# A change to a kernel

A Trainium2 kernel in Tile. Each change is traced through the code before it is run; then its result is given, and at the end why.

## The inputs

From the reference program:

~~~python
kernel_name = 'mk_prb_d1_jaxref_r4_f0e1e1'
~~~

The reference program's inputs, by name, type and shape:

~~~text
L0_attn_query: float32 [2, 2048, 256]
L0_attn_Wq: float32 [256, 256]
L0_attn_bq: float32 [256]
L0_attn_Wk: float32 [256, 256]
L0_attn_bk: float32 [256]
L0_attn_Wv: float32 [256, 256]
L0_attn_bv: float32 [256]
L0_attn_Wo: float32 [256, 256]
L0_attn_bo: float32 [256]
L0_attn_gq: float32 [256]
L0_attn_betaq: float32 [256]
L0_attn_gk: float32 [256]
L0_attn_betak: float32 [256]
L0_attn_gv: float32 [256]
L0_attn_betav: float32 [256]
L0_attn_go: float32 [256]
L0_attn_betao: float32 [256]
L0_attn_scale: float32 []
L0_ffn_router_w: float32 [8, 256]
L0_ffn_up_proj: float32 [8, 256, 512]
L0_ffn_down_proj: float32 [8, 256, 256]
~~~

## The kernel

This version passes the check below. Parts that the changes do not touch are left out, as marked.

~~~python
from contextlib import ExitStack
import numpy as np
import concourse.bass as bass
import concourse.tile as tile
from concourse import mybir
from concourse._compat import with_exitstack
F16 = mybir.dt.float16
F32 = mybir.dt.float32
F8 = mybir.dt.float8e4
F32R = mybir.dt.float32r
I32 = mybir.dt.int32
U8 = mybir.dt.uint8
AF = mybir.ActivationFunctionType
ALU = mybir.AluOpType
AX = mybir.AxisListType
PE = mybir.EngineType.PE
POOL = mybir.EngineType.Pool
SP = mybir.EngineType.SP
B, N, D = 2, 2048, 256
HEADS = 16
DH = D // HEADS
E = 8
P = 128
TB = 512
NT = TB // P
NBLK = N // TB
NM = N // P
KD = D // P
TOK = B * N
TILES = TOK // P
BLOCKS = TOK // TB
EPS = 1e-5
WQ = 3 * D + E
CAP = TOK + P
ROWS = E * CAP + P
ROW = D + 16
TO, GATE, MARK, END = D, D + 2, D + 4, D + 6
AHEAD = 7
NOWHERE = float(1 << 20)
FFN_TILES = 2 * TOK // P + E - 1
FIRST = 5
FULL = (2 * FIRST * TB - E * (P - 1) + P - 1) // P
STAGES = ((0, FULL), (FULL, FFN_TILES))
COVERED = FULL + (TOK // P + E - 1) - (TOK - E * (P - 1) + P - 1) // P
START = 8.0
PERIODS = ((NM + 1, 3.25), ((FIRST + 1) * NT, 6.3), (TILES, 7.6))
FFN_PERIOD = 2.4
BESIDE = 2
def timeline():
    s, t = [], START
    for end, period in PERIODS:
        while len(s) < end:
            s.append(t)
            t += period
    f, first = [], s[PERIODS[1][0]] + 2.0
    while len(f) < FFN_TILES:
        last = f[-1] if f else first
        f.append(last + (PERIODS[2][1] / BESIDE if last < t - 1 else FFN_PERIOD) if f else first)
    return s, f
S, F = timeline()
LAST_ROOT = F[0] - 0.5
NEAR = [-15, -8, -4, -2, -1, 0, 1, 2, 4, 8, 15]
def position_bias():
    d = np.abs(np.arange(N)[:, None] - np.arange(N)[None, :]).astype(np.float32)
    bias = np.maximum(np.ceil(np.log2(np.float32(N - 1) / (d + np.float32(1.0)))), 0.0)
    return bias + DH // 2
def shape_constants():
    bias = position_bias()
    tiles = bias.reshape(NM, P, NM, P)
    near = np.zeros((P, len(NEAR), P))
    for n, dist in enumerate(NEAR):
        m = max(0, -dist)
        near[:, n] = tiles[m, :, m + dist, :]
    far = np.zeros((P, 3, NM, N))
    for m in range(NM):
        for q in range(NM):
            if q - m in NEAR:
                continue
# ... lines 79 to 83 left out
            far[0, 2, m, q * P : (q + 1) * P] = d[-1]
            assert not d[1:-1].any()
    coarse = np.zeros((P, N // 2))
    form = np.zeros((P, P))
    for h in range(2):
        at = h * P // 2
# ... lines 90 to 98 left out
    parts = [
# ... lines 100 to 107 left out
        np.tile(np.arange(E, 0, -1), (P, NT)),
        np.tile(np.arange(E) * CAP, (P, 1)),
        np.tile(np.arange(FFN_TILES) * P, (P, 1)),
        np.tile(np.arange(FFN_TILES), (P, 1)),
    ]
    out = np.concatenate(parts, axis=1).astype(np.float16)
    assert (out.astype(np.float64) == np.concatenate(parts, axis=1)).all()
    return out, np.cumsum([0] + [a.shape[1] for a in parts])
CONSTS, CUTS = shape_constants()
def shape_numbers():
    p = np.arange(P)[:, None]
    to = p[:, :, None] + P * np.arange(TILES)[None, :, None] + TOK * np.array([1, 0])[None, None, :]
    return np.concatenate([np.eye(P), to.reshape(P, -1)], axis=1).astype(np.float32)
NUMBERS = shape_numbers()
def bias_rows():
    low = (np.arange(8) >= 4).astype(np.float32)[:, None]
    both = np.kron(np.tile(np.eye(4), (2, 1)), np.ones((1, P)))
    return np.concatenate([low, 1 - 2 * low, both * (1 - low), both], axis=1).astype(np.float16)
BIAS_PARTS = bias_rows()
@with_exitstack
# ... lines 128 to 141 left out
):
    nc = tc.nc
    class InOrder:
        def __init__(self, engine):
            self.engine = engine
        def __getattr__(self, name):
            call = getattr(self.engine, name)
            if not callable(call):
                return call
            return lambda *a, **k: tc.keep_in_program_order(call(*a, **k))
    act, dve, pe, pool, sync = (InOrder(e) for e in (nc.scalar, nc.vector, nc.tensor, nc.gpsimd, nc.sync))
    agenda = []
    def at(t, do, *args):
        agenda.append((t, len(agenda), do, args))
        return t
    cp = ctx.enter_context(tc.tile_pool(name="const", bufs=1))
    dr = ctx.enter_context(tc.tile_pool(name="dram", bufs=1, space=bass.MemoryType.DRAM))
    wk = ctx.enter_context(tc.tile_pool(name="work", bufs=2))
    weights_scope, qkv_scope, start_scope, early_scope = (ExitStack() for _ in range(4))
    wp = weights_scope.enter_context(tc.tile_pool(name="weights", bufs=1, side="right"))
    ps = ctx.enter_context(tc.tile_pool(name="ps", bufs=1, space=bass.MemoryType.PSUM))
    xp = qkv_scope.enter_context(tc.tile_pool(name="x", bufs=1, side="right"))
    sp = start_scope.enter_context(tc.tile_pool(name="start", bufs=1))
    BANKS = {"a": 3, "b": 2, "t": 2}
    def psum(name, kind="t", dtype=F32, cols=512):
        return ps.tile([P, cols], dtype, tag=kind, name=name, bufs=BANKS[kind])
    xs = dr.tile([ROWS, ROW], F32, tag="xs", name="xs")
    planes = dr.tile([2 * TOK, D], F32, tag="planes", name="planes")
    levels = dr.tile([1, 4 * D], F32, tag="levels", name="levels")
    def const(shape, dtype, name):
        return cp.tile(shape, dtype, tag=name, name=name)
    def passing(shape, dtype, name, pool=sp):
        return pool.tile(shape, dtype, tag=name, name=name)
    def tokens(t, i):
        return t[i // NBLK, (i % NBLK) * TB : (i % NBLK + 1) * TB, :].rearrange("(t p) d -> p t d", p=P)
    xb = {}
    def load_x(n):
        xb[n] = xp.tile([P, D], F32, tag="x", name=f"x{n}", bufs=AHEAD)
        b, m = divmod(n, NM)
        sync.dma_start(xb[n], x[b, m * P : (m + 1) * P, :])
    load_x(0)
# ... lines 183 to 188 left out
    for k in range(KD):
        sync.dma_start(w_raw[:, k, :], wqkv[k * P : (k + 1) * P, :])
    parts = passing([8, BIAS_PARTS.shape[1]], F16, "parts")
    pool.dma_start(parts, bias_parts)
    num = const([P, NUMBERS.shape[1]], F32, "num")
    sync.dma_start(num, numbers)
    gb = passing([P, 2, 8], F32, "gb")
    sync.dma_start(gb, vec[:, 4 * D :].rearrange("o (k p j) -> (o p) k j", k=2, p=P))
    for n in range(1, AHEAD):
        load_x(n)
    is_low, sign_high = parts[:, 0:1], parts[:, 1:2]
    pick, pick_both = parts[:, 2 : 2 + 4 * P], parts[:, 2 + 4 * P :]
    con = const([P, CONSTS.shape[1]], F16, "con")
    scale_sb = const([P, 1], F32, "scale_sb")
    wo_raw = passing([P, KD, D], F32, "wo_raw", xp)
    def later_loads():
        for lo, hi in ((CUTS[2], CUTS[-1]), (0, CUTS[2])):
            pool.dma_start(con[:, lo:hi], consts[:, lo:hi])
        pool.dma_start(wo_raw, wo.rearrange("(k p) f -> p k f", p=P))
        pool.dma_start(scale_sb, scale.broadcast_to([P, 1]))
    def c16(n):
        return con[:, CUTS[n] : CUTS[n + 1]]
    near = c16(0).rearrange("p (n c) -> p n c", c=P)
    coarse = c16(1)
    form = c16(2)
    heads, ident16, upper, ones16 = c16(3), c16(4), c16(5), c16(6)
    half = c16(7)[: 3 * NM, :]
    rank = c16(8).rearrange("p (t e) -> p t e", e=E)
    first_row, steps, tile_no = c16(9), c16(10), c16(11)
    ident, token = num[:, :P], num[:, P:].rearrange("p (n u) -> p n u", u=2)
    def filled(shape, value, name, dtype=F32):
        t = const(shape, dtype, name)
        pool.memset(t, value)
        return t
    eps = const([P, 1], F32, "eps")
    dve.memset(eps, EPS)
    root = const([P, 1], F32, "root")
    act.activation(root, eps, AF.Sqrt)
    minus_half = filled([P, 1], -0.5, "minus_half")
    halves = filled([P, NT], 0.5, "halves")
    eulers = filled([P, NT], float(np.e), "eulers")
    ones_f = filled([P, 2 * E], 1.0, "ones_f")
    bias_r, spread_r = const([8, D], F32R, "bias_r"), const([8, 4 * P], F32R, "spread_r")
    def add_bias(dst, norm, stop=False):
        pe.matmul(dst, spread_r[:, norm * P : (norm + 1) * P], bias_r, start=False, stop=stop)
    counts = [filled([P, 1, E], 0.0, f"counts{u}", F16) for u in range(2)]
    masks = [filled([P, NT - 1 + NT, E], 0.0, f"masks{u}", F16) for u in range(2)]
    signs = passing([8, D], F16, "signs")
    sign = {}
    def make_signs():
        dve.tensor_scalar(signs, small[:, 1, :], 0.0, 2.0, ALU.is_ge, ALU.mult)
        yield
        dve.tensor_scalar(signs, signs, -1.0, None, ALU.add)
        yield
        for u in range(2):
            ps = psum(f"signs{u}", "ab"[u])
            for n in (2 * u, 2 * u + 1):
                sign[n] = ps[:, n % 2 * D : (n % 2 + 1) * D]
                pe.matmul(sign[n], pick[:, n * P : (n + 1) * P], signs, start=n % 2 == 0, stop=n % 2 == 1)
        yield
        pool.tensor_copy(spread_r, pick_both)
        later_loads()
    def mean_of(src, name):
        junk = xp.tile([P, D], F16, tag="junk", name=f"{name}j", bufs=1)
        mean = xp.tile([P, 1], F32, tag="wmean", name=f"{name}m", bufs=8)
        act.activation(junk, src, AF.Copy, scale=1.0 / D, accum_out=mean)
        return mean
    def centred(src, mean, sgn):
        dve.scalar_tensor_tensor(src, src, mean, sgn, ALU.subtract, ALU.mult)
    def high(hi, src):
        act.copy(hi, src)
    def low(lo, hi, src):
        dve.tensor_tensor(lo, src, hi.bitcast(F32), ALU.subtract)
    wo_hi, wo_lo = const([P, KD, D], F32R, "wo_hi"), const([P, KD, D], F32R, "wo_lo")
    def output_weights(t):
        means = {}
        def first(k):
            means[k] = mean_of(wo_raw[:, k, :], f"wo{k}")
        for k in range(KD):
            at(t, first, k)
            at(t + 0.5, lambda k=k: centred(wo_raw[:, k, :], means[k], sign[3]))
        at(S[2], high, wo_hi, wo_raw)
        at(S[2] + 0.6, low, wo_lo, wo_hi, wo_raw)
    level = const([P, 4 * D], F32, "level")
    def make_levels():
        g, beta = gb[:, 0, :], gb[:, 1, :]
        sg, t8 = passing([P, 8], F32, "sg8"), passing([P, 8], F32, "t8")
        dve.tensor_scalar(sg, g, 0.0, 2.0, ALU.is_ge, ALU.mult)
        yield
        dve.tensor_scalar(sg, sg, -1.0, None, ALU.add)
        yield
        dve.tensor_scalar(beta, beta, -1.0, 1.0, ALU.mult, ALU.add)
# ... lines 281 to 283 left out
        yield
        dve.tensor_scalar(g, g, 1.2e-38, None, ALU.max)
        yield
        dve.reciprocal(g, g)
# ... lines 288 to 293 left out
        yield
    def load_levels():
        sync.dma_start(level, levels[0:1, :].broadcast_to([P, 4 * D]))
    def make_biases():
        b, g = small[:, 0, :], small[:, 1, :]
        b_hi, m8 = passing([8, D], F32, "b_hi"), passing([8, 1], F32, "m8")
# ... lines 300 to 310 left out
    def deviation(var, n, name, t, by_pool):
        s = wk.tile([P, n], F32, tag=f"s{n}", name=f"{name}c", bufs=4)
# ... lines 313 to 316 left out
        s0 = wk.tile([P, n], F32, tag=f"s0{n}", name=f"{name}a", bufs=4)
        r0 = wk.tile([P, n], F32, tag=f"r0{n}", name=f"{name}b", bufs=4)
# ... lines 319 to 323 left out
        ]
    def fire(dst, y, norm, s):
        dve.scalar_tensor_tensor(
            dst, level[:, norm * D : (norm + 1) * D], s, y, ALU.mult, ALU.is_le, saturate=False
        )
    def mean_square(dst, y, name):
        junk = wk.tile([P, D], F16, tag="sq", name=name, bufs=1)
        act.activation(junk, y, AF.Square, scale=1.0 / 16, accum_out=dst)
    up_hi, up_lo = (passing([P, E, KD, 2 * D], F32R, n, wp) for n in ("up_hi", "up_lo"))
    dn_hi, dn_lo = (passing([P, E, KD, D], F32R, n, wp) for n in ("dn_hi", "dn_lo"))
    def halved(g, what):
        of = slice(2 * g, 2 * g + 2)
        hi, lo, src = (up_hi, up_lo, up) if what == "up" else (dn_hi, dn_lo, down)
        hi, lo = (w[:, of, :, :].rearrange("p e k f -> p (e k) f") for w in (hi, lo))
        return hi, lo, src[of].rearrange("e (k p) f -> p (e k) f", p=P)
    def load_high(g, what):
        hi, _, src = halved(g, what)
        pool.dma_start(hi, src)
    def negate(g, what, part):
        hi, lo, _ = halved(g, what)
        n = 1 if what == "up" else 2
        of = slice(part * n, (part + 1) * n)
        act.activation(lo[:, of, :], hi[:, of, :].bitcast(F32), AF.Copy, scale=-1.0)
    def add_all(g, what):
        _, lo, src = halved(g, what)
        pool.dma_start(lo, src, accum_op=ALU.add)
    st = {}
# ... lines 351 to 353 left out
    xr, xT, yq, var_of, devs, spk, kv_sum = {}, {}, {}, {}, {}, {}, {}
    def statistics(n):
        i, t = divmod(n, NT)
        if t == 0:
            st[i] = {"mv": xp.tile([P, NT, 2], F32, tag="mvx", name=f"mvx{i}", bufs=2)}
        s6 = xp.tile([P, dve.BN_STATS_DIM], F32, tag="bn", name=f"bn{n}", bufs=4)
        dve.bn_stats(s6, xb[n])
        dve.bn_aggr(st[i]["mv"][:, t, :], s6)
    def norms(i, lo, hi, t, gap):
        c = hi - lo
        def begin():
            mv = st[i]["mv"][:, lo:hi, :]
            s, more = deviation(mv[:, :, 1], c, f"rx{i}_{lo}", t, t > LAST_ROOT)
            r = xp.tile([P, NT], F32, tag="rx", name=f"rx{i}_{lo}", bufs=2)
            off = xp.tile([P, NT], F32, tag="off", name=f"off{i}_{lo}", bufs=2)
            todo.extend(more)
            todo.append(lambda: dve.tensor_scalar(s, s, 0.5, None, ALU.mult))
            todo.append(lambda: dve.reciprocal(r[:, :c], s))
            todo.append(
                lambda: dve.scalar_tensor_tensor(off[:, :c], mv[:, :, 0], -1.0, r[:, :c], ALU.mult, ALU.mult)
            )
            for n in range(lo, hi):
                xr[i * NT + n] = r[:, n - lo : n - lo + 1], off[:, n - lo : n - lo + 1]
        todo = []
        at(t, begin)
        for m in range(6):
            t_end = at(t + 0.5 + gap * m, lambda: todo.pop(0)() if todo else None)
        return t_end
    def normed(n):
        i, t = divmod(n, NT)
        if t == 0:
            st[i]["rows"] = row_bufs[i % 3]
            st[i]["lg"] = xp.tile([P, NT, E], F32, tag="lg", name=f"lg{i}", bufs=2)
        r, off = xr.pop(n)
        act.activation(st[i]["rows"][:, t, :D], xb.pop(n), AF.Identity, scale=r, bias=off)
    def turn(parts, key, src, name):
        pt = psum(f"{name}p", cols=D)
        for k in range(KD):
            pe.transpose(pt[:, k * P : (k + 1) * P], src[:, k * P : (k + 1) * P], ident)
        parts[key] = [pt]
    def turn_high(parts, key, name):
        hi = wk.tile([P, D], F32R, tag="hi", name=f"{name}h", bufs=4)
        high(hi, parts[key][0])
        parts[key].append(hi)
    def turn_low(parts, key, name):
        pt, hi = parts[key]
        lo = wk.tile([P, D], F32R, tag="lo", name=f"{name}l", bufs=4)
        low(lo, hi, pt)
        parts[key] = hi, lo
    def project(n, second):
        a_hi, a_lo = xT[n]
        if second:
            y, c = psum(f"yb{n}", "b"), slice(2 * D, WQ)
            xT.pop(n)
        else:
            y, c = psum(f"ya{n}", "a"), slice(0, 2 * D)
        seq = []
        for k in range(KD):
# ... lines 412 to 417 left out
        else:
            for u in range(2):
                add_bias(y[:, u * D : (u + 1) * D], u, stop=u == 1)
        yq.setdefault(n, []).append(y)
    def squares(n, w):
        if w == 0:
            var_of[n] = wk.tile([P, 3], F32, tag="var", name=f"var{n}", bufs=4)
        var = var_of[n]
        y = yq[n][0][:, w * D : (w + 1) * D] if w < 2 else yq[n][1][:, :D]
        mean_square(var[:, w : w + 1], y, f"sq{n}_{w}")
    def logits(n):
        i, t = divmod(n, NT)
        dve.tensor_copy(st[i]["lg"][:, t, :], yq[n][1][:, D : D + E])
    def roots(n, t):
        devs[n] = deviation(var_of.pop(n), 3, f"dv{n}", t, t > LAST_ROOT)
    def spikes(n, w):
        b, m = divmod(n, NM)
        y = yq[n][0][:, w * D : (w + 1) * D] if w < 2 else yq[n][1][:, :D]
        if w == 0:
            dst = wk.tile([P, D], F16, tag="q", name=f"q{n}", bufs=2)
        elif w == 1:
            dst = wk.tile([P, D], F8, tag="k", name=f"k{n}", bufs=2)
        else:
            dst = v_sb[b][m]
        fire(dst, y, w, devs[n][0][:, w : w + 1])
        spk[n, w] = dst
    def turn_queries(n):
        pq = psum(f"pq{n}", dtype=F16, cols=D)
        q = spk.pop((n, 0))
        for ch in range(KD):
            c = slice(ch * P, (ch + 1) * P)
            pe.transpose(pq[:, c], q[:, c], ident16)
        spk[n, 0] = pq
    def queries(n):
        i, t = divmod(n, NT)
        b = n // NM
        act.activation(
            qT[b][i % NBLK][:, :, t * P : (t + 1) * P], spk.pop((n, 0)).rearrange("p (k c) -> p k c", k=KD),
            AF.Identity, bias=minus_half, saturate=False,
        )
    def keys_by_values(n):
        b, m = divmod(n, NM)
        if m == 0:
            kv_sum[b] = ps.tile([P, D], F32, tag="kv", name=f"kv{b}", bufs=1)
        k, v = spk.pop((n, 1)), spk.pop((n, 2))
        for ch in range(KD):
            c = slice(ch * P, (ch + 1) * P)
            pe.matmul(kv_sum[b][:, c], k[:, c], v[:, c], start=m == 0 and ch == 0, stop=False)
    def apart(ins, group="rows", late=False):
        tc.declare_no_dep(ins.ins, group=group, reason="every row has one writer")
        tc.add_to_no_dep_group(group, ins.ins)
        if late:
            tc.add_to_no_dep_group("late", ins.ins)
        tc.keep_in_program_order(ins)
    def small_tile(shape, name, i, dtype=F32):
        return wk.tile(shape, dtype, tag=name, name=f"{name}{i}")
    def route(i):
        s = st[i]
        lg, rows = s["lg"], s["rows"]
        def wide(a):
            return a.unsqueeze(2).broadcast_to([P, NT, E])
        mk = small_tile([P, 2, NT, E], "mk", i, F16)
        top = small_tile([P, 2, NT], "top", i)
        best = small_tile([P, 2, NT], "best", i)
        c = small_tile([P, NT, E], "c", i)
        src = lg
        for u in range(2):
            dve.tensor_reduce(top[:, u], src, AX.X, ALU.max)
            yield
            dve.tensor_tensor(c, src, wide(top[:, u]), ALU.is_equal)
            yield
            dve.tensor_tensor(c, c, rank, ALU.mult)
            yield
            dve.tensor_reduce(best[:, u], c, AX.X, ALU.max)
            yield
            dve.tensor_tensor(mk[:, u], rank, wide(best[:, u]), ALU.is_equal)
            yield
            if u == 0:
                rest = small_tile([P, NT, E], "rest", i)
                dve.scalar_tensor_tensor(rest, mk[:, 0], -3e38, lg, ALU.mult, ALU.add)
                src = rest
                yield
        gap, share = small_tile([P, NT], "gap", i), small_tile([P, NT], "share", i)
        dve.tensor_tensor(gap, top[:, 1], top[:, 0], ALU.subtract)
        pool.tensor_tensor(gap, eulers, gap, ALU.pow)
        m = masks[i % 2][:, NT - 1 :, :]
        dve.tensor_tensor(m, mk[:, 0], mk[:, 1], ALU.add)
        yield
        got = small_tile([P, E], "got", i)
        dve.tensor_reduce(got, m.rearrange("p t e -> p e t"), AX.X, ALU.add)
        was, now = counts[i % 2], counts[(i + 1) % 2]
        mx = masks[i % 2]
        pr = psum(f"pr{i}", cols=NT * E)
        pr3 = pr.rearrange("p (t e) -> p t e", e=E)
        pe.matmul(pr3, upper, m, start=True, stop=False)
        for back in range(1, NT):
            pe.matmul(pr3, ones16, mx[:, NT - 1 - back : 2 * NT - 1 - back, :], start=False, stop=False)
        pe.matmul(pr3, ones16, was.broadcast_to([P, NT, E]), start=False, stop=True)
        yield
        dve.tensor_copy(rows[:, :, TO : TO + 2], token[:, i * NT : (i + 1) * NT])
        dve.tensor_copy(rows[:, :, MARK : MARK + 2], best.rearrange("p u t -> p t u"))
        dve.tensor_tensor(now[:, 0, :], was[:, 0, :], got, ALU.add)
        yield
        dve.tensor_scalar(share, gap, 1.0, None, ALU.add)
        yield
        dve.reciprocal(share, share)
        dve.tensor_tensor(c, pr3, first_row.unsqueeze(1).broadcast_to([P, NT, E]), ALU.add)
        yield
        dve.tensor_copy(rows[:, :, GATE + 1], share)
        dve.tensor_tensor(rows[:, :, GATE], gap, share, ALU.mult)
        w = small_tile([P, 2, NT, E], "w", i)
        dve.tensor_tensor(w, mk, c.unsqueeze(1).broadcast_to([P, 2, NT, E]), ALU.mult)
        yield
        slot = wk.tile([P, 2, NT], I32, tag="slot", name=f"slot{i}", bufs=3)
        with nc.allow_low_precision("whole numbers below 2^24"):
            dve.tensor_reduce(slot, w, AX.X, ALU.add)
        for t in range(NT):
            for u in range(2):
                yield
                apart(
                    nc.gpsimd.indirect_dma_start(
                        out=xs,
                        out_offset=bass.IndirectOffsetOnAxis(ap=slot[:, u, t : t + 1], axis=0),
                        in_=rows[:, t, :],
                        in_offset=None,
                    ),
                    late=i >= FIRST,
                )
    plan = {}
    of_stage = {}
    taken, covered = const([P, E], F32, "taken"), const([P, E], F32, "covered")
    def tmp(shape, name, i, dtype=F32):
        return wk.tile(shape, dtype, tag=f"m{name}", name=f"m{name}{i}", bufs=1)
    def count(i):
        pc = psum(f"pc{i}", cols=E)
        pe.matmul(pc, ones16, counts[i % 2][:, 0, :], start=True, stop=True)
        n = const([P, E], F32, f"n{i}")
        dve.tensor_copy(n, pc)
        return n
    def full_tiles(dst, n, i):
        more = tmp([P, E, TOK // P], "more", i, F16)
        dve.tensor_tensor(
            more,
            n.unsqueeze(2).broadcast_to([P, E, TOK // P]),
            steps[:, : TOK // P].unsqueeze(1).broadcast_to([P, E, TOK // P]),
            ALU.is_gt,
        )
        yield
        dve.tensor_reduce(dst, more, AX.X, ALU.add)
    def cover():
        n = count(NBLK)
        yield
        yield from full_tiles(covered, n, "c")
    def pads():
        pad = const([P, ROW], F32, "pad")
        pool.memset(pad, 0.0)
        pool.memset(pad[:, TO : TO + 2], NOWHERE)
        apart(nc.gpsimd.dma_start(xs[E * CAP :, :], pad), late=True)
        ends = const([1, E], I32, "ends")
        dve.tensor_tensor(ends, counted[BLOCKS][0:1, :], first_row[0:1, :], ALU.add)
        yield
        _, ats = nc.values_load_multi_w_load_instructions(
# ... lines 580 to 588 left out
        tiles, final = hi - lo, stage == len(STAGES) - 1
# ... lines 590 to 668 left out
    sums, kv, sT, zb, pos, pws, vos = {}, {}, {}, {}, {}, {}, {}
    def tile_sums(b):
        pr = pos[b] = psum(f"psum{b}", cols=D)
        wide = P // 2 + 3 * NM
        for m in range(NM):
            pe.matmul(pr[:wide, :], form[:, NM - 1 - m : NM - 1 - m + wide], v_sb[b][m], start=m == 0, stop=m == NM - 1)
    def keep_sums(b):
        wide = P // 2 + 3 * NM
        sums[b] = wk.tile([wide, D], F16, tag="sums", name=f"sums{b}", bufs=1)
        act.copy(sums[b], pos.pop(b)[:wide, :])
    def halve_keys(b):
        for ch in range(KD):
            c = slice(ch * P, (ch + 1) * P)
            pe.matmul(kv_sum[b][:, c], half, sums[b][: 3 * NM, c], start=False, stop=ch == KD - 1)
    def keep_keys(b):
        kv[b] = wk.tile([P, KD, P], F16, tag="kvs", name=f"kvs{b}", bufs=1)
        for ch in range(KD):
            dve.scalar_tensor_tensor(
                kv[b][:, ch, :], kv_sum[b][:, ch * P : (ch + 1) * P], 2.0, heads, ALU.mult, ALU.mult
            )
    def mix(b, j, ch):
        c = slice(ch * P, (ch + 1) * P)
        po = pos[b, j, ch] = psum(f"po{b}_{j}_{ch}", "a")
        at = j // 2 * P // 2
        pe.matmul(
            po, sums[b][at : at + 3 * NM, c], coarse[at : at + 3 * NM, j % 2 * TB : (j % 2 + 1) * TB],
            start=True, stop=False,
        )
        for m in range(NM):
            q = j * NT
            while q < (j + 1) * NT:
                if q - m not in NEAR:
                    q += 1
                    continue
                end = q
                while end < (j + 1) * NT and end - m in NEAR:
                    end += 1
                n = NEAR.index(q - m)
# ... lines 707 to 713 left out
                    stop=False,
                )
                q = end
        pe.matmul(po, kv[b][:, ch, :], qT[b][j][:, ch, :], start=False, stop=True)
    def beyond(b, j, ch):
        sT[b, j, ch] = wk.tile([P, TB], F32R, tag="sT", name=f"sT{b}_{j}_{ch}", bufs=3)
        dve.tensor_scalar(sT[b, j, ch], pos.pop((b, j, ch)), scale_sb, 0.5, ALU.mult, ALU.is_ge)
    def outward(b, j, h):
        i = b * NBLK + j
        pw = pws[i, h] = psum(f"pw{i}_{h}", "a")
        for u in range(2):
            t = 2 * h + u
            dst = pw[:, u * D : (u + 1) * D]
            for ch in range(KD):
                s = sT[b, j, ch][:, t * P : (t + 1) * P]
                pe.matmul(dst, s, wo_hi[:, ch, :], start=u == 0 and ch == 0, stop=False)
                pe.matmul(dst, s, wo_lo[:, ch, :], start=False, stop=False)
            add_bias(dst, 3, stop=u == 1)
    def out_squares(i, h, u):
        if u == 0:
            vos[i, h] = wk.tile([P, 2], F32, tag="varo", name=f"varo{i}_{h}", bufs=4)
        mean_square(vos[i, h][:, u : u + 1], pws[i, h][:, u * D : (u + 1) * D], f"sqo{i}_{h}{u}")
    def out_roots(i, h):
        vos[i, h] = deviation(vos[i, h], 2, f"dvo{i}_{h}", 0, False)
    def reach(i, h, u):
        if h == 0 and u == 0:
            zb[i] = (cp if i < NBLK else pools["tail"]).tile([P, NT, D], F8, tag=f"z{i}", name=f"z{i}")
        fire(zb[i][:, 2 * h + u, :], pws[i, h][:, u * D : (u + 1) * D], 3, vos[i, h][0][:, u : u + 1])
    def attention(b, t, span, then=None):
        units = [("mix", 0, 0), ("mix", 0, 1)]
        for j in range(1, NBLK + 1):
            if j < NBLK:
                units.append(("mix", j, 0))
            units += [("out", j - 1, h) for h in range(2)]
            if j < NBLK:
                units.append(("mix", j, 1))
        at(t, tile_sums, b)
        at(t + 1.8, keep_sums, b)
        cost = {"mix": 1.75, "out": 1.1}
        total = sum(cost[u[0]] for u in units)
        at(t + 2.4, halve_keys, b)
        at(t + 2.8, keep_keys, b)
        t += 3.0
        for kind, j, c in units:
            if kind == "mix":
                at(t, mix, b, j, c)
                at(t + 1.9, beyond, b, j, c)
            else:
                i = b * NBLK + j
                at(t, outward, b, j, c)
                for u in range(2):
                    at(t + 0.7 + 0.5 * u, out_squares, i, c, u)
                at(t + 1.6, out_roots, i, c)
                for m in range(3):
                    at(t + 2.0 + 0.25 * m, lambda i=i, c=c: vos[i, c][1].pop(0)())
                for u in range(2):
                    at(t + 2.8 + 0.45 * u, reach, i, c, u)
                if b:
                    then(i, c, t + 3.8)
            t += cost[kind] / total * (span - 3.0)
        return t
    f, gT, hT = {}, {}, {}
    regs = {}
    pools = {}
    def spike_tiles(pool, b):
        v_sb[b] = [pool.tile([P, D], F8, tag=f"v{b}_{m}", name=f"v{b}_{m}") for m in range(NM)]
        qT[b] = [pool.tile([P, KD, TB], F8, tag=f"qT{b}_{j}", name=f"qT{b}_{j}") for j in range(NBLK)]
    v_sb, qT = {}, {}
    spike_tiles(cp, 1)
    def open_early():
        start_scope.close()
        spike_tiles(early_scope.enter_context(tc.tile_pool(name="early", bufs=1, reuse_waits="tile")), 0)
    def open_experts():
        early_scope.close()
        pools["experts"] = ctx.enter_context(tc.tile_pool(name="experts", bufs=2, reuse_waits="tile"))
    def ffn_load(n):
        xg = pools["experts"].tile([P, ROW], F32, tag="xg", name=f"xg{n}", bufs=5)
        row, mark = plan[n]
        r = nc.values_load(
            row, engines=[SP], min_val=0, max_val=E * CAP,
            skip_runtime_bounds_check_because="the row is clamped",
        )
        load = sync.dma_start(xg, xs[bass.ds(r, P), :]).ins
        tc.add_to_no_dep_group("rows", load)
        if n < FULL:
            tc.declare_no_dep(load, group="late", reason="the first stage's rows are full")
        f[n] = {"xg": xg, "mark": mark}
    def ffn_own(n):
        xg = f[n].pop("xg")
        f[n]["both"] = both = pools["experts"].tile([P, 2, 2], F32, tag="both", name=f"both{n}", bufs=8)
        dve.scalar_tensor_tensor(
            both, xg[:, MARK : MARK + 2].unsqueeze(1).broadcast_to([P, 2, 2]), f[n].pop("mark"),
            xg[:, TO : TO + 4].rearrange("p (w u) -> p w u", u=2), ALU.not_equal, ALU.mult,
        )
    def ffn_sum(n):
        f[n]["of"] = of = pools["experts"].tile([P, 2], F32, tag="of", name=f"of{n}", bufs=16)
        dve.tensor_reduce(of, f[n].pop("both"), AX.X, ALU.add)
    def ffn_dest(n):
        dest = f[n]["dest"] = pools["experts"].tile([P, 1], I32, tag="dest", name=f"dest{n}", bufs=16)
        dve.tensor_copy(dest, f[n]["of"][:, 0:1])
    def expert_of(n):
        if n not in regs:
            src, m, tiles = of_stage[n]
            hi = min(m + 8, tiles)
            _, vals = nc.values_load_multi_w_load_instructions(
                src[0:1, m:hi], engines=[PE], min_val=0, max_val=E - 1,
                skip_runtime_bounds_check_because="the expert is clamped",
            )
            regs.update({n + d: v for d, v in enumerate(vals)})
        return regs[n]
    def picked(w, e, k):
        return w[:, bass.ds(e, 1), k, :].rearrange("p a f -> p (a f)")
    def product(dst, parts, hi, lo, e):
        a_hi, a_lo = parts
        for k in range(KD):
            c = slice(k * P, (k + 1) * P)
            pe.matmul(dst, a_hi[:, c], picked(hi, e, k), start=k == 0, stop=False)
            pe.matmul(dst, a_hi[:, c], picked(lo, e, k), start=False, stop=False)
            pe.matmul(dst, a_lo[:, c], picked(hi, e, k), start=False, stop=k == KD - 1)
    def ffn_up(n):
        ph = f[n]["ph"] = psum(f"ph{n}", "a")
        product(ph, gT.pop(n), up_hi, up_lo, expert_of(n))
    def ffn_silu(n):
        hid = f[n]["hid"] = pools["experts"].tile([P, D], F32, tag="hid", name=f"hid{n}", bufs=2)
        act.activation(hid, f[n]["ph"][:, :D], AF.Silu)
    def ffn_times(n):
        hid = f[n]["hid"]
        dve.tensor_tensor(hid, hid, f[n].pop("ph")[:, D:], ALU.mult)
    def ffn_down(n):
        pd = f[n]["pd"] = psum(f"pd{n}", "b", cols=D)
        product(pd, hT.pop(n), dn_hi, dn_lo, expert_of(n))
    def ffn_share(n):
        y = f[n]["y"] = pools["experts"].tile([P, D], F32, tag="y", name=f"y{n}", bufs=5)
        act.activation(y, f[n].pop("pd"), AF.Copy, scale=f[n]["of"][:, 1:2])
    def ffn_store(n):
        g = f.pop(n)
        apart(
            nc.gpsimd.indirect_dma_start(
                out=planes,
                out_offset=bass.IndirectOffsetOnAxis(ap=g["dest"][:, 0:1], axis=0),
                in_=g["y"],
                in_offset=None,
                bounds_check=2 * TOK - 1,
                oob_is_err=False,
# ... lines 858 to 860 left out
    def experts(n):
        t = F[n]
        at(t - 8, ffn_load, n)
        at(t - 2.75, lambda: turn(gT, n, f[n]["xg"], f"gT{n}"))
        at(t - 2.4, turn_high, gT, n, f"gT{n}")
        at(t - 2.1, turn_low, gT, n, f"gT{n}")
        at(t - 1.4, ffn_own, n)
        at(t - 0.9, ffn_sum, n)
        at(t - 0.4, ffn_dest, n)
        at(t, ffn_up, n)
        at(t + 1.4, ffn_silu, n)
        at(t + 1.75, ffn_times, n)
        at(t + 3.6, lambda: turn(hT, n, f[n].pop("hid"), f"hT{n}"))
        at(t + 3.9, turn_high, hT, n, f"hT{n}")
        at(t + 4.2, turn_low, hT, n, f"hT{n}")
        at(t + 6.1, ffn_down, n)
        at(t + 6.9, ffn_share, n)
        at(t + 7.3, ffn_store, n)
    xz = {}
    def reload_x(i, pool):
        xz[i] = pool.tile([P, NT, D], F32, tag=f"xz{i}", name=f"xz{i}", bufs=1)
        sync.dma_start(xz[i], tokens(x, i))
    def gather(i, u):
        at = u * TOK + i * TB
        tc.add_to_no_dep_group(
            "planes",
            pool.dma_start(
                xz[i], planes[at : at + TB, :].rearrange("(t p) d -> p t d", p=P), accum_op=ALU.add
            ).ins,
        )
    def store(i):
        sync.dma_start(tokens(out, i), xz[i])
    def in_steps(t, gap, pieces, n=40):
        made = []
        def piece():
            if not made:
                made.append(pieces())
            next(made[0], None)
        def rest():
            for _ in made[0]:
                pass
        for m in range(n):
            at(t + m * gap, piece)
        return at(t + n * gap, rest)
    wq_hi, wq_lo = passing([P, KD, WQ], F32R, "wq_hi", xp), passing([P, KD, WQ], F32R, "wq_lo", xp)
    means = {}
    at(3.0, statistics, 0)
    normed_from = {0: norms(0, 0, 1, 3.3, 0.22)}
    signs_from = in_steps(3.05, 0.25, make_signs, 3)
    projected_from = [0, 0]
    for m, (k, n) in enumerate([(0, 0), (0, 1), (1, 0), (1, 1), (0, 2), (1, 2)]):
        src = w_raw[:, k, n * D : (n + 1) * D]
        def take_mean(k=k, n=n, src=src):
            means[k, n] = mean_of(src, f"w{k}{n}")
        t = 3.8 + m * 0.45 + n // 2 * 1.8
        at(t, take_mean)
        at(max(t + 0.5, signs_from), lambda k=k, n=n, src=src: centred(src, means[k, n], sign[n]))
        if n:
            c = slice(0, 2 * D) if n == 1 else slice(2 * D, WQ)
            hi, lo, src = wq_hi[:, k, c], wq_lo[:, k, c], w_raw[:, k, c]
            at(t + 1.0, high, hi, src)
            projected_from[n // 2] = at(t + 1.5, low, lo, hi, src)
    spikes_from = at(in_steps(5.4, 0.21, make_levels, 9), load_levels)
    projected_from[0] = max(projected_from[0], in_steps(3.8, 1.5, make_biases, 3))
    for n in range(1, NT):
        t = at(4.9 + 0.5 * n, statistics, n)
    normed_from.update({n: norms(0, 1, NT, t + 0.1, 0.22) for n in (1,)})
    for n in range(TILES):
        i, tt = divmod(n, NT)
        t = S[n]
        if n >= AHEAD:
            at(S[n - AHEAD] - 2.5, load_x, n)
        if i:
            at(S[i * NT] - 7.5 - 0.8 * (NT - 1 - tt), statistics, n)
            if tt == 0:
                normed_from[n] = norms(i, 0, NT, S[n] - 7.0, 0.3)
        normed_from.setdefault(n, normed_from.get(n - 1))
        when = at(max(t - 3.2, normed_from[n]), normed, n)
        when = at(max(t - 1.65, when), lambda n=n, i=i, tt=tt: turn(xT, n, st[i]["rows"][:, tt, :D], f"xT{n}"))
        when = at(max(t - 1.35, when), turn_high, xT, n, f"xT{n}")
        when = at(max(t - 1.0, when), turn_low, xT, n, f"xT{n}")
        t = at(max(t, when, projected_from[0]), project, n, False)
        at(max(t + 1.7, projected_from[1]), project, n, True)
        for w in range(3):
            at(t + (1.65, 2.0, 2.7)[w], squares, n, w)
        at(t + 2.75, logits, n)
        at(t + 3.1, roots, n, t + 3.1)
        for m in range(3):
            at(t + 3.4 + 0.25 * m, lambda n=n: devs[n][1].pop(0)() if devs[n][1] else None)
        for w in range(3):
            at(max(t + 4.2, spikes_from) + 0.45 * w, spikes, n, w)
        at(t + 5.3, turn_queries, n)
        at(t + 5.6, queries, n)
        at(t + 6.0, keys_by_values, n)
    for i in range(BLOCKS):
        in_steps(S[i * NT + NT - 1] + 4.0, 0.3, lambda i=i: route(i))
    output_weights(9.0)
    of = [(g, what) for g in range(E // 2) for what in ("up", "down")]
    t, gap = S[3], (S[FIRST * NT] - S[3]) / 24
    for m, o in enumerate(of):
        at(t - 8, load_high, *o)
        for part in range(4 if o[1] == "up" else 2):
            at(t, negate, *o, part)
            t += gap
        at(t, add_all, *o)
    end_of = {i: S[i * NT - 1] + 10.5 for i in (NBLK, FIRST, BLOCKS)}
    in_steps(end_of[NBLK], 0.3, cover)
    in_steps(end_of[FIRST], 0.35, lambda: tile_map(0))
    in_steps(end_of[BLOCKS], 0.35, lambda: tile_map(1))
    in_steps(end_of[BLOCKS] + 1.0, 1.0, pads)
    at(11, open_early)
    at(F[0] - 8.5, open_experts)
    for n in range(FFN_TILES):
        experts(n)
    def add_spikes(i, h):
        t = slice(2 * h, 2 * h + 2)
        dve.tensor_tensor(xz[i][:, t], xz[i][:, t], zb[i][:, t], ALU.add)
    def give(i, h, t):
        t = max(t, done + 18)
        at(t, add_spikes, i, h)
        if h:
            at(t + 0.7, store, i)
    attention(0, S[NM - 1] + 6.1, F[0] - 4 - (S[NM - 1] + 6.1))
    done = F[-1] + 1.3
    attention(1, done, 28.0, give)
    def open_again():
        qkv_scope.close()
        pools["again"] = (ctx.enter_context(tc.tile_pool(name="again", bufs=1, reuse_waits="tile")))
    def open_tail():
        weights_scope.close()
        pools["tail"] = (ctx.enter_context(tc.tile_pool(name="tail", bufs=1, side="right", reuse_waits="tile")))
    at(S[-1] + 45, open_again)
    for i in range(NBLK):
        t = F[COVERED] + 14 + 10 * i
        at(t - 6, lambda i=i: reload_x(i, pools["again"]))
        at(t, gather, i, 0)
        at(t + 7, gather, i, 1)
        at(t + 14, lambda i=i: pool.tensor_tensor(xz[i], xz[i], zb[i], ALU.add))
        at(t + 19, store, i)
    at(done + 6.5, open_tail)
    for i in range(NBLK, BLOCKS):
        at(done + 6.6, lambda i=i: reload_x(i, pools["tail"]))
        for u in range(2):
            at(done + 10 + 5 * u + 1.2 * (i - NBLK), gather, i, u)
    for _, _, do, args in sorted(agenda, key=lambda a: a[:2]):
        do(*args)
_IN_SHAPES = ["x", "wqkv", "wo", "vec", "scale", "up", "down", "consts", "numbers", "bias_parts"]
def kernel(**inputs):
    import concourse.bacc as bacc
    from concourse.bass_utils import run_bass_kernel_spmd
    def of(name):
        return np.asarray(inputs["L0_" + name])
    names = ["q", "k", "v", "o"]
    given = {
        "x": of("attn_query"),
        "wqkv": np.concatenate(
            [of(f"attn_W{n}").T for n in names[:3]] + [of("ffn_router_w").T], axis=1
        ),
        "wo": of("attn_Wo").T,
        "vec": np.concatenate(
            [of(f"attn_{kind}{n}") for kind in ("b", "g", "beta") for n in names]
        ).reshape(1, -1),
        "scale": of("attn_scale").reshape(1, 1),
        "up": of("ffn_up_proj"),
        "down": of("ffn_down_proj"),
        "consts": CONSTS,
        "numbers": NUMBERS,
        "bias_parts": BIAS_PARTS,
    }
    nc = bacc.Bacc("TRN2", target_bir_lowering=False, num_devices=1)
    arrays, args = {}, []
    for name in _IN_SHAPES:
        a = np.ascontiguousarray(given[name])
        arrays[f"in_{name}"] = a
        args.append(
            nc.dram_tensor(f"in_{name}", a.shape, mybir.dt.from_np(a.dtype), kind="ExternalInput").ap()
        )
    args.append(nc.dram_tensor("out_x", (B, N, D), F32, kind="ExternalOutput").ap())
    with tile.TileContext(nc) as tc:
        spiking_attention_moe(tc, *args)
    r = run_bass_kernel_spmd(nc, [arrays], core_ids=[0])
    return r.results[0]["out_x"]
~~~

## The check

Each version is built for the chip and then run in the instruction-level simulator with its race detector on. The run must end, and the outputs must be finite and agree with the reference within bounds. A version can fail by a data race, a semaphore race, a deadlock, NaN or inf, wrong values, a read of memory that it has not written, or a refusal by the build. The simulator fills memory that was never written with NaN and refuses most reads of bytes that still belong to an earlier tile. Tile gives a tile its slot at its first write; tiles of one tag take their slots in the order in which the code first writes them, while other ready work may be reordered; a deadlock over slots is found when the kernel is built.

## Change 1, to the kernel above

~~~diff
--- before.py
+++ after.py
@@ -1,3 +1,4 @@
+import heapq
 from contextlib import ExitStack
 import numpy as np
 import concourse.bass as bass
@@ -35,7 +36,7 @@
 ROWS = E * CAP + P
 ROW = D + 16
 TO, GATE, MARK, END = D, D + 2, D + 4, D + 6
-AHEAD = 7
+AHEAD = 9
 NOWHERE = float(1 << 20)
 FFN_TILES = 2 * TOK // P + E - 1
 FIRST = 5
@@ -152,8 +153,17 @@
     act, dve, pe, pool, sync = (InOrder(e) for e in (nc.scalar, nc.vector, nc.tensor, nc.gpsimd, nc.sync))
     agenda = []
     def at(t, do, *args):
-        agenda.append((t, len(agenda), do, args))
+        heapq.heappush(agenda, (t, at.calls, do, args))
+        at.calls += 1
         return t
+    at.calls = 0
+    def in_steps(t, gap, pieces):
+        def piece(t, made):
+            made = made or pieces()
+            for more in made:
+                at(t + gap + (more or 0), piece, t + gap + (more or 0), made)
+                break
+        at(t, piece, t, None)
     cp = ctx.enter_context(tc.tile_pool(name="const", bufs=1))
     dr = ctx.enter_context(tc.tile_pool(name="dram", bufs=1, space=bass.MemoryType.DRAM))
     wk = ctx.enter_context(tc.tile_pool(name="work", bufs=2))
@@ -246,8 +256,7 @@
                 sign[n] = ps[:, n % 2 * D : (n % 2 + 1) * D]
                 pe.matmul(sign[n], pick[:, n * P : (n + 1) * P], signs, start=n % 2 == 0, stop=n % 2 == 1)
         yield
-        pool.tensor_copy(spread_r, pick_both)
-        later_loads()
+        act.copy(spread_r, pick_both)
     def mean_of(src, name):
         junk = xp.tile([P, D], F16, tag="junk", name=f"{name}j", bufs=1)
         mean = xp.tile([P, 1], F32, tag="wmean", name=f"{name}m", bufs=8)
@@ -434,9 +443,9 @@
         b, m = divmod(n, NM)
         y = yq[n][0][:, w * D : (w + 1) * D] if w < 2 else yq[n][1][:, :D]
         if w == 0:
-            dst = wk.tile([P, D], F16, tag="q", name=f"q{n}", bufs=2)
+            dst = wk.tile([P, D], F16, tag="q", name=f"q{n}", bufs=3)
         elif w == 1:
-            dst = wk.tile([P, D], F8, tag="k", name=f"k{n}", bufs=2)
+            dst = wk.tile([P, D], F8, tag="k", name=f"k{n}", bufs=3)
         else:
             dst = v_sb[b][m]
         fire(dst, y, w, devs[n][0][:, w : w + 1])
@@ -507,13 +516,14 @@
         dve.tensor_reduce(got, m.rearrange("p t e -> p e t"), AX.X, ALU.add)
         was, now = counts[i % 2], counts[(i + 1) % 2]
         mx = masks[i % 2]
+        yield 2.0
         pr = psum(f"pr{i}", cols=NT * E)
         pr3 = pr.rearrange("p (t e) -> p t e", e=E)
         pe.matmul(pr3, upper, m, start=True, stop=False)
         for back in range(1, NT):
             pe.matmul(pr3, ones16, mx[:, NT - 1 - back : 2 * NT - 1 - back, :], start=False, stop=False)
         pe.matmul(pr3, ones16, was.broadcast_to([P, NT, E]), start=False, stop=True)
-        yield
+        yield 2.0
         dve.tensor_copy(rows[:, :, TO : TO + 2], token[:, i * NT : (i + 1) * NT])
         dve.tensor_copy(rows[:, :, MARK : MARK + 2], best.rearrange("p u t -> p t u"))
         dve.tensor_tensor(now[:, 0, :], was[:, 0, :], got, ALU.add)
@@ -533,7 +543,7 @@
             dve.tensor_reduce(slot, w, AX.X, ALU.add)
         for t in range(NT):
             for u in range(2):
-                yield
+                yield 1.0
                 apart(
                     nc.gpsimd.indirect_dma_start(
                         out=xs,
@@ -720,7 +730,7 @@
         dve.tensor_scalar(sT[b, j, ch], pos.pop((b, j, ch)), scale_sb, 0.5, ALU.mult, ALU.is_ge)
     def outward(b, j, h):
         i = b * NBLK + j
-        pw = pws[i, h] = psum(f"pw{i}_{h}", "a")
+        pw = pws[i, h] = psum(f"pw{i}_{h}", "b")
         for u in range(2):
             t = 2 * h + u
             dst = pw[:, u * D : (u + 1) * D]
@@ -875,7 +885,7 @@
         at(t + 4.2, turn_low, hT, n, f"hT{n}")
         at(t + 6.1, ffn_down, n)
         at(t + 6.9, ffn_share, n)
-        at(t + 7.3, ffn_store, n)
+        at(t + 8.6, ffn_store, n)
     xz = {}
     def reload_x(i, pool):
         xz[i] = pool.tile([P, NT, D], F32, tag=f"xz{i}", name=f"xz{i}", bufs=1)
@@ -890,23 +900,13 @@
         )
     def store(i):
         sync.dma_start(tokens(out, i), xz[i])
-    def in_steps(t, gap, pieces, n=40):
-        made = []
-        def piece():
-            if not made:
-                made.append(pieces())
-            next(made[0], None)
-        def rest():
-            for _ in made[0]:
-                pass
-        for m in range(n):
-            at(t + m * gap, piece)
-        return at(t + n * gap, rest)
     wq_hi, wq_lo = passing([P, KD, WQ], F32R, "wq_hi", xp), passing([P, KD, WQ], F32R, "wq_lo", xp)
     means = {}
+    at(6.5, later_loads)
     at(3.0, statistics, 0)
     normed_from = {0: norms(0, 0, 1, 3.3, 0.22)}
-    signs_from = in_steps(3.05, 0.25, make_signs, 3)
+    in_steps(3.05, 0.25, make_signs)
+    signs_from = 3.8
     projected_from = [0, 0]
     for m, (k, n) in enumerate([(0, 0), (0, 1), (1, 0), (1, 1), (0, 2), (1, 2)]):
         src = w_raw[:, k, n * D : (n + 1) * D]
@@ -920,10 +920,12 @@
             hi, lo, src = wq_hi[:, k, c], wq_lo[:, k, c], w_raw[:, k, c]
             at(t + 1.0, high, hi, src)
             projected_from[n // 2] = at(t + 1.5, low, lo, hi, src)
-    spikes_from = at(in_steps(5.4, 0.21, make_levels, 9), load_levels)
-    projected_from[0] = max(projected_from[0], in_steps(3.8, 1.5, make_biases, 3))
+    in_steps(5.4, 0.21, make_levels)
+    spikes_from = at(5.4 + 0.21 * 10, load_levels)
+    in_steps(3.8, 0.8, make_biases)
+    projected_from[0] = max(projected_from[0], 3.8 + 0.8 * 3)
     for n in range(1, NT):
-        t = at(4.9 + 0.5 * n, statistics, n)
+        t = at(6.2 + 0.5 * n, statistics, n)
     normed_from.update({n: norms(0, 1, NT, t + 0.1, 0.22) for n in (1,)})
     for n in range(TILES):
         i, tt = divmod(n, NT)
@@ -931,14 +933,14 @@
         if n >= AHEAD:
             at(S[n - AHEAD] - 2.5, load_x, n)
         if i:
-            at(S[i * NT] - 7.5 - 0.8 * (NT - 1 - tt), statistics, n)
+            at(S[i * NT] - 12.5 - 0.9 * (NT - 1 - tt), statistics, n)
             if tt == 0:
-                normed_from[n] = norms(i, 0, NT, S[n] - 7.0, 0.3)
+                normed_from[n] = norms(i, 0, NT, S[n] - 10.0, 0.3)
         normed_from.setdefault(n, normed_from.get(n - 1))
-        when = at(max(t - 3.2, normed_from[n]), normed, n)
-        when = at(max(t - 1.65, when), lambda n=n, i=i, tt=tt: turn(xT, n, st[i]["rows"][:, tt, :D], f"xT{n}"))
-        when = at(max(t - 1.35, when), turn_high, xT, n, f"xT{n}")
-        when = at(max(t - 1.0, when), turn_low, xT, n, f"xT{n}")
+        when = at(max(t - 5.6, normed_from[n]), normed, n)
+        when = at(max(t - 4.3, when), lambda n=n, i=i, tt=tt: turn(xT, n, st[i]["rows"][:, tt, :D], f"xT{n}"))
+        when = at(max(t - 4.0, when), turn_high, xT, n, f"xT{n}")
+        when = at(max(t - 3.5, when), turn_low, xT, n, f"xT{n}")
         t = at(max(t, when, projected_from[0]), project, n, False)
         at(max(t + 1.7, projected_from[1]), project, n, True)
         for w in range(3):
@@ -949,9 +951,9 @@
             at(t + 3.4 + 0.25 * m, lambda n=n: devs[n][1].pop(0)() if devs[n][1] else None)
         for w in range(3):
             at(max(t + 4.2, spikes_from) + 0.45 * w, spikes, n, w)
-        at(t + 5.3, turn_queries, n)
-        at(t + 5.6, queries, n)
-        at(t + 6.0, keys_by_values, n)
+        at(t + 7.2, turn_queries, n)
+        at(t + 7.5, queries, n)
+        at(t + 7.7, keys_by_values, n)
     for i in range(BLOCKS):
         in_steps(S[i * NT + NT - 1] + 4.0, 0.3, lambda i=i: route(i))
     output_weights(9.0)
@@ -963,7 +965,7 @@
             at(t, negate, *o, part)
             t += gap
         at(t, add_all, *o)
-    end_of = {i: S[i * NT - 1] + 10.5 for i in (NBLK, FIRST, BLOCKS)}
+    end_of = {i: S[i * NT - 1] + 14.5 for i in (NBLK, FIRST, BLOCKS)}
     in_steps(end_of[NBLK], 0.3, cover)
     in_steps(end_of[FIRST], 0.35, lambda: tile_map(0))
     in_steps(end_of[BLOCKS], 0.35, lambda: tile_map(1))
@@ -980,7 +982,7 @@
         at(t, add_spikes, i, h)
         if h:
             at(t + 0.7, store, i)
-    attention(0, S[NM - 1] + 6.1, F[0] - 4 - (S[NM - 1] + 6.1))
+    attention(0, S[NM - 1] + 7.8, F[0] - 4 - (S[NM - 1] + 7.8))
     done = F[-1] + 1.3
     attention(1, done, 28.0, give)
     def open_again():
@@ -1002,7 +1004,8 @@
         at(done + 6.6, lambda i=i: reload_x(i, pools["tail"]))
         for u in range(2):
             at(done + 10 + 5 * u + 1.2 * (i - NBLK), gather, i, u)
-    for _, _, do, args in sorted(agenda, key=lambda a: a[:2]):
+    while agenda:
+        _, _, do, args = heapq.heappop(agenda)
         do(*args)
 _IN_SHAPES = ["x", "wqkv", "wo", "vec", "scale", "up", "down", "consts", "numbers", "bias_parts"]
 def kernel(**inputs):
~~~

### Trace

1. The diff, hunk by hunk.
- `heapq` import; `AHEAD` 7 to 9: tag "x" has 9 slots of 1 KiB per partition.
- `at` pushes on a heap; the new `in_steps` pushes each next piece when the last has run, at `t + gap + (more or 0)`; `rest` is gone.
- `spread_r` is written by `act.copy`; `later_loads` moves to 6.5.
- Tags "q" and "k" go to 3 slots.
- `route`: two `yield 2.0`, and `yield 1.0` before each scatter.
- `outward`: PSUM tag "a" (3 banks) becomes "b" (2 banks).
- `ffn_store` at t + 8.6; `load_levels`, `make_biases`, statistics, norms, `normed`, `turn` and queries get new times.
- `end_of` becomes +14.5; `attention(0)` starts at S[15] + 7.8; the agenda is popped from the heap.

2. Does the heap lose or reorder pieces? `for more in made: ... break` leaves the generator open, because `made` is passed on. `make_signs` runs at 3.05, 3.30, 3.55 and 3.80; the sign matmuls are at 3.55 and the first `centred` at 3.8. `spread_r` is written at 3.80 and read by `add_bias` from 8.0. The ACT copy from F16 to F32R in SBUF is a plain engine write. Closed.

3. Is `levels` written before `load_levels` at 5.4 + 2.1 = 7.5? Pieces are 0.21 apart. Five yields are printed; the gaps of 3 and 6 lines in `make_levels` leave room for few more, and a tenth piece would be at 7.29. `make_biases` is partly left out; its piece 5 would be at 7.8, before the first `project` at 8.0. Nothing printed contradicts either.

4. Who reads `con`, `wo_raw` or `scale_sb` before 6.5? `turn` uses `ident`, which is in `num`. `wo_raw` is first read at 9.0, `ident16` at 15.2. Closed by those times.

5. Are x tiles loaded before they are read? `statistics(4)` is at 21 - 12.5 - 2.7 = 5.8, and x4 is among the nine first loads. x9 is loaded at 5.5 and read at 19.7; x31 at 92.25, read at 125.25. x10 is traced at 8.75, before `normed(1)` at 9.4 frees x1's slot; nothing ahead of `normed(1)` waits on a later sync load, so that inversion only delays. The growth is 2 KiB for x and 768 bytes for q and k; a total cannot be formed.

6. `route` overlaps itself: a block takes 19.8 and the first four blocks start 13 apart. Scatters run from S[4i+3] + 14.7 to + 23.8. For block 0 the last is at 41.55, and `normed(12)` at 41.4 writes the same `row_bufs[0]`. It writes t = 0 only, whose scatters were at 32.45 and 33.75; `normed(15)` comes later. Small tiles have two slots and at most two blocks are live. `now` is written at S + 12.2 and `count` reads at S + 14.5. Block 4's last scatter is at 99.65, `ffn_load(0)` at 101.35. Closed, except that `tile_map(0)` must end within 31 pieces; its lines are left out.

7. Tag "t": `pr` now lives 2.9, from S + 9.9 to S + 12.8. `pq` and `pt` of the same 3.25 period do not overlap each other, so at most two are live. The slots come from a free pool, so one free slot is enough. `psum0` (64.55 to 66.35) meets `pt18` (65.25 to 66.05) only. Closed.

8. Tag "b" now holds `yb`, `pw` and `pd` in two banks, after the early `signs1`. The times are as follows.
- S[15] = 56.75, S[17] = 63.25, S[19] = 75.85, S[24] = 107.35, F[0] = 109.35.
- `attention(0)` starts at 64.55 with a span of 40.8. Units start at 67.55; the total cost is 8·1.75 + 8·1.1 = 22.8, so a mix takes 2.9013 and an out 1.8237.
- After three mixes, `outward(0,0,0)` is at 76.254 and `outward(0,0,1)` at 78.078.
- `yb19` is first written at 75.85 + 1.7 = 77.55, and last read by `spikes(19, 2)` at 80.95.
- `pw0_0` is last read by `reach(0, 0, 1)` at 76.254 + 3.25 = 79.504.

At 78.078, then, `pw0_0` and `yb19` are both live. The PE's first write of `pw0_1` must wait until `reach(0,0,1)` has run on DVE at 79.504 or the spike at 80.95.

9. Is that only a delay? It is if nothing ahead of `reach(0,0,1)` on DVE needs the blocked matmul. The next ACT reader is `out_squares(0, 1, 0)` at 78.078 + 0.7 = 78.778, which reads `pw0_1`. `InOrder` puts every ACT, DVE and PE call through `tc.keep_in_program_order`, so later ACT work stays behind it.
- `pw0_0`'s own deviation steps are at 78.254, 78.504 and 78.754, just ahead of 78.778, so they do not close a cycle.
- `roots(19)` is at 78.95, with steps at 79.25, 79.50 and 79.75. `by_pool` is `t > LAST_ROOT`, that is 78.95 > 108.85, false. The name `LAST_ROOT` and the preload `act.activation(root, eps, AF.Sqrt)` put the square root on ACT. The body of `deviation` is partly left out: whether the root is issued at 78.95 or as the first step at 79.25, it is behind 78.778 on ACT.
- A DVE step that uses that root follows at 79.25 or 79.50, both before `reach(0,0,1)` at 79.504.

10. The cycle: PE `outward(0,0,1)` waits for a "b" bank; the bank needs DVE `reach(0,0,1)`; DVE has a step of tile 19's deviation ahead of it; that step needs ACT's root; ACT has `out_squares(0,1,0)` ahead of it; that one needs PE `outward(0,0,1)`. The other bank does not help: `spikes(19, 2)` is still later on DVE and needs the same deviation. The Trainium skill's ScalarE and VectorE queues are strict FIFO, so the chip offers no way round either.

11. Remaining places. `ffn_store` at +8.6 keeps five `y` slots: three or four are live at a period of 2.4. `q` written at S + 4.2 and read at S + 7.2 fits three slots, and so does `k`, from S + 4.65 to S + 7.7. The first out pair of `attention(0)` is already enough for step 10.

12. Weighing: the moves of loads, routes and statistics hold on the printed lines. Two `pw` tiles beside a `yb` in two banks are met first, in fixed program order and with no dependence on data. The one reservation is the hidden body of `deviation`. The expected outcome is that the build finds a slot deadlock.

Verdict before the run: it deadlocks (chance of passing: 14 in 100).

### Result

The version deadlocked.

~~~text
DeadlockException: Deadlock detected!
Tile x30_2090 (needed by I-2091, InstDMACopy from kernel.py::152) is waiting for a slot of tag 'x' of pool 'x' (bufs=9); all of that tag's slots are held by x21_1110, x22_1185, x23_1273, x24_1351, x25_1421, x26_1484, x27_1639, x28_1791, x29_1934.
Tile pw0_1_1895 (needed by I-1896, InstMatmult from kernel.py::152) is waiting for a slot of tag 'b' of pool 'ps' (bufs=2); all of that tag's slots are held by pw0_0_1843, yb19_1875.
If the tiles on a line above must be live at the same time, raise bufs= for their tag or give some of them another tag.
  line 1042, in kernel: with tile.TileContext(nc) as tc:
~~~

## Trying a fix

Step 10 found this cycle: `pw0_1` waits for one of two "b" banks, held by `pw0_0` and `yb19`, because `outward` moved to "b". `x30` follows: `normed(21)`, which releases `x21`, stands behind the stall on ACT. A third bank is one cure; only "a" has three.

~~~diff
--- before.py
+++ after.py
@@ -731,5 +731,5 @@
     def outward(b, j, h):
         i = b * NBLK + j
-        pw = pws[i, h] = psum(f"pw{i}_{h}", "b")
+        pw = pws[i, h] = psum(f"pw{i}_{h}", "a")
         for u in range(2):
             t = 2 * h + u
~~~

On the printed times "a" never exceeds three live tiles: at 78.078 `pw0_0`, `ya19`, `pw0_1`; at 79.902 `pw0_1`, `ya19` and a `po`. Similar triples recur up to 103.526, and in `attention(1)`. "b" keeps `yb` and `pd`. Space is unchanged. The remaining risk lies past the stall: `pr`, `gT1` and `pt25` meet in "t" near 110.95, where `gT1` can still drain, and the left-out `tile_map` lines could hide a late reader. Chance of passing: 77 in 100.

The patched version passed the check.

The patched version passed, so `pw` in "a" cures the deadlock for the check, on the failing version's agenda; it was not run on a chip. It gives up only the move of the output tiles to "b"; the rest of the change stays. The meeting of `pr`, `gT1` and `pt25` in "t" proved harmless here.

## Why change 1 failed

The rule that decides: a PSUM tile takes a bank at its first write, and a wait for a bank can end only if the releasing reads do not depend on the write that waits. They can depend on it through a chain over several engines, made of each engine's fixed order and of the data passed between engines. `InOrder` fixes the order of each engine. Before the change both output tiles and the projection's `ya19` had the three banks of "a", so no such wait arose.

On a chip. The build stops while the instructions are being ordered, so no program exists and nothing reaches a chip.

On a chip. The build stops while the instructions are being ordered, so no program exists and nothing reaches a chip.

The trace in hindsight. Steps 8 to 10 decided it. Two links of step 10 rested on the left-out body of `deviation`: that one of its DVE steps is ahead of `reach(0,0,1)`, and that this step needs ACT's root. The runs agree with them but do not show those lines.

False words:
- Step 2: "the first `centred` at 3.8"; it is max(3.8 + 0.5, 3.8) = 4.3.
- Step 3: "its piece 5 would be at 7.8"; counted from one, as the tenth piece at 7.29 is, the fifth is at 3.8 + 4 · 0.8 = 7.0 and the sixth at 7.8.
- Step 6: "must end within 31 pieces"; from 90.35 in steps of 0.35, 32 pieces come before 101.35, the last at 101.2.
- Step 7: "so at most two are live"; at 110.95 `pr5` joins `gT1` (110.40 to 111.05) and `pt25` (turned at 110.65, read until 111.45) in tag "t". That is a wait for `gT1`'s last read, and it can end.
- Step 11: "three or four are live at a period of 2.4"; `y` runs from t + 6.9 to t + 8.6, and the next starts at t + 9.3, so by the agenda one is live.

The patched version, which keeps all the other edits, settles the doubts on `make_levels`, `make_biases`, `tile_map(0)` and space as far as the check goes.

To carry over. When a change moves a PSUM tile to a tag with fewer banks, list the tiles of that tag live at each request, and follow each engine's fixed order and the data passed between engines to see whether the releasing reads depend, directly or through other engines, on the write that waits.
